# Scalar engine filler work between the embedding look-ups and the product copies, with a new source operand

A Trainium2 kernel in raw Bass, reviewed for correctness before it was run.

## The reference

~~~python
import numpy as np
import jax
import jax.numpy as jnp
def _softmax(x, axis=-1):
    return jax.nn.softmax(x, axis=axis)
def _gelu(x):
    return jax.nn.gelu(x, approximate=True)
def _silu(x):
    return jax.nn.silu(x)
def _sigmoid(x):
    return jax.nn.sigmoid(x)
def _layernorm(x, axis=-1, eps=1e-05):
    m = jnp.mean(x, axis=axis, keepdims=True)
    v = jnp.var(x, axis=axis, keepdims=True)
    return (x - m) / jnp.sqrt(v + eps)
def _scatter_add(tgt, idx, src, axis=0):
    return tgt.at[idx].add(src)
def _segment_sum(src, seg, n):
    return jax.ops.segment_sum(src, seg, n)
kernel_name = 'mk_dlrm_tower_d1_rec_r8_7f6306'
def setup_inputs(seed: int=0):
    np.random.seed(seed)
    _w = jnp.asarray
    def _rec_inputs():
        import jax
        import jax.numpy as jnp
        _tk = jax.random.key(seed)
        ids = jnp.stack([jax.random.randint(jax.random.fold_in(_tk, 200 + f), (512,), 0, v, jnp.int32) for f, v in enumerate([125000, 1000, 12500, 12500, 12500, 1250, 1000, 12500, 12500, 1250, 12500, 12500, 1250, 12500, 1000, 1250, 1250, 1250, 1000, 1000, 1000, 1000, 1000, 1250, 1250, 1250])], axis=1)
        tbl_0 = 0.05 * jax.random.normal(jax.random.fold_in(_tk, 500 + 0), (125000, 128), jnp.float32)
        tbl_1 = 0.05 * jax.random.normal(jax.random.fold_in(_tk, 500 + 1), (1000, 128), jnp.float32)
        tbl_2 = 0.05 * jax.random.normal(jax.random.fold_in(_tk, 500 + 2), (12500, 128), jnp.float32)
        tbl_3 = 0.05 * jax.random.normal(jax.random.fold_in(_tk, 500 + 3), (12500, 128), jnp.float32)
        tbl_4 = 0.05 * jax.random.normal(jax.random.fold_in(_tk, 500 + 4), (12500, 128), jnp.float32)
        tbl_5 = 0.05 * jax.random.normal(jax.random.fold_in(_tk, 500 + 5), (1250, 128), jnp.float32)
        tbl_6 = 0.05 * jax.random.normal(jax.random.fold_in(_tk, 500 + 6), (1000, 128), jnp.float32)
        tbl_7 = 0.05 * jax.random.normal(jax.random.fold_in(_tk, 500 + 7), (12500, 128), jnp.float32)
        tbl_8 = 0.05 * jax.random.normal(jax.random.fold_in(_tk, 500 + 8), (12500, 128), jnp.float32)
        tbl_9 = 0.05 * jax.random.normal(jax.random.fold_in(_tk, 500 + 9), (1250, 128), jnp.float32)
        tbl_10 = 0.05 * jax.random.normal(jax.random.fold_in(_tk, 500 + 10), (12500, 128), jnp.float32)
        tbl_11 = 0.05 * jax.random.normal(jax.random.fold_in(_tk, 500 + 11), (12500, 128), jnp.float32)
        tbl_12 = 0.05 * jax.random.normal(jax.random.fold_in(_tk, 500 + 12), (1250, 128), jnp.float32)
        tbl_13 = 0.05 * jax.random.normal(jax.random.fold_in(_tk, 500 + 13), (12500, 128), jnp.float32)
        tbl_14 = 0.05 * jax.random.normal(jax.random.fold_in(_tk, 500 + 14), (1000, 128), jnp.float32)
        tbl_15 = 0.05 * jax.random.normal(jax.random.fold_in(_tk, 500 + 15), (1250, 128), jnp.float32)
        tbl_16 = 0.05 * jax.random.normal(jax.random.fold_in(_tk, 500 + 16), (1250, 128), jnp.float32)
        tbl_17 = 0.05 * jax.random.normal(jax.random.fold_in(_tk, 500 + 17), (1250, 128), jnp.float32)
        tbl_18 = 0.05 * jax.random.normal(jax.random.fold_in(_tk, 500 + 18), (1000, 128), jnp.float32)
        tbl_19 = 0.05 * jax.random.normal(jax.random.fold_in(_tk, 500 + 19), (1000, 128), jnp.float32)
        tbl_20 = 0.05 * jax.random.normal(jax.random.fold_in(_tk, 500 + 20), (1000, 128), jnp.float32)
        tbl_21 = 0.05 * jax.random.normal(jax.random.fold_in(_tk, 500 + 21), (1000, 128), jnp.float32)
        tbl_22 = 0.05 * jax.random.normal(jax.random.fold_in(_tk, 500 + 22), (1000, 128), jnp.float32)
        tbl_23 = 0.05 * jax.random.normal(jax.random.fold_in(_tk, 500 + 23), (1250, 128), jnp.float32)
        tbl_24 = 0.05 * jax.random.normal(jax.random.fold_in(_tk, 500 + 24), (1250, 128), jnp.float32)
        tbl_25 = 0.05 * jax.random.normal(jax.random.fold_in(_tk, 500 + 25), (1250, 128), jnp.float32)
        _rk = jax.random.fold_in(_tk, 7)
        r_dense_features = -0.000520686 + 1.00062 * jax.random.normal(jax.random.fold_in(_rk, 101), (512, 128), jnp.float32)
        W_top1 = 0.0405887 * jax.random.normal(jax.random.fold_in(_tk, 801), (607, 512), jnp.float32)
        W_top2 = 0.0441942 * jax.random.normal(jax.random.fold_in(_tk, 802), (512, 256), jnp.float32)
        W_top3 = 0.0625 * jax.random.normal(jax.random.fold_in(_tk, 803), (256, 1), jnp.float32)
        b_top1 = jnp.zeros((512,), jnp.float32)
        b_top2 = jnp.zeros((256,), jnp.float32)
        return (r_dense_features, ids, tbl_0, tbl_1, tbl_2, tbl_3, tbl_4, tbl_5, tbl_6, tbl_7, tbl_8, tbl_9, tbl_10, tbl_11, tbl_12, tbl_13, tbl_14, tbl_15, tbl_16, tbl_17, tbl_18, tbl_19, tbl_20, tbl_21, tbl_22, tbl_23, tbl_24, tbl_25, W_top1, b_top1, W_top2, b_top2, W_top3)
    r_dense_features, ids, tbl_0, tbl_1, tbl_2, tbl_3, tbl_4, tbl_5, tbl_6, tbl_7, tbl_8, tbl_9, tbl_10, tbl_11, tbl_12, tbl_13, tbl_14, tbl_15, tbl_16, tbl_17, tbl_18, tbl_19, tbl_20, tbl_21, tbl_22, tbl_23, tbl_24, tbl_25, W_top1, b_top1, W_top2, b_top2, W_top3 = _rec_inputs()
    def _L0_rec_setup():
        import jax, jax.numpy as jnp
        import numpy as np
        F = 26
        N = F + 1
        _TRIU_I, _TRIU_J = np.triu_indices(N, k=1)
        key = jax.random.key(seed)
        k1, k2 = jax.random.split(key)
        B, D = (2048, 128)
        dense_features = jax.random.normal(k1, (B, D), dtype=jnp.float32)
        sparse_features = jax.random.normal(k2, (B, F, D), dtype=jnp.float32)
        return {'dense_features': dense_features, 'sparse_features': sparse_features}
    _L0_rec_all = _L0_rec_setup()
    _L0_rec_in = {k: v for k, v in _L0_rec_all.items() if k in ()}
    del _L0_rec_all
    return {'r_dense_features': r_dense_features, 'ids': ids, 'tbl_0': tbl_0, 'tbl_1': tbl_1, 'tbl_2': tbl_2, 'tbl_3': tbl_3, 'tbl_4': tbl_4, 'tbl_5': tbl_5, 'tbl_6': tbl_6, 'tbl_7': tbl_7, 'tbl_8': tbl_8, 'tbl_9': tbl_9, 'tbl_10': tbl_10, 'tbl_11': tbl_11, 'tbl_12': tbl_12, 'tbl_13': tbl_13, 'tbl_14': tbl_14, 'tbl_15': tbl_15, 'tbl_16': tbl_16, 'tbl_17': tbl_17, 'tbl_18': tbl_18, 'tbl_19': tbl_19, 'tbl_20': tbl_20, 'tbl_21': tbl_21, 'tbl_22': tbl_22, 'tbl_23': tbl_23, 'tbl_24': tbl_24, 'tbl_25': tbl_25, 'W_top1': W_top1, 'b_top1': b_top1, 'W_top2': W_top2, 'b_top2': b_top2, 'W_top3': W_top3}
def reference(r_dense_features, ids, tbl_0, tbl_1, tbl_2, tbl_3, tbl_4, tbl_5, tbl_6, tbl_7, tbl_8, tbl_9, tbl_10, tbl_11, tbl_12, tbl_13, tbl_14, tbl_15, tbl_16, tbl_17, tbl_18, tbl_19, tbl_20, tbl_21, tbl_22, tbl_23, tbl_24, tbl_25, W_top1, b_top1, W_top2, b_top2, W_top3):
    import jax
    import jax.numpy as jnp
    def _L0_rec_ref(dense_features, sparse_features):
        import jax, jax.numpy as jnp
        import numpy as np
        F = 26
        N = F + 1
        _TRIU_I, _TRIU_J = np.triu_indices(N, k=1)
        combined = jnp.concatenate([dense_features[:, None, :], sparse_features], axis=1)
        interactions = jnp.einsum('bnd,bmd->bnm', combined, combined)
        interactions_flat = interactions[:, _TRIU_I, _TRIU_J]
        return jnp.concatenate([dense_features, interactions_flat], axis=1)
    e = jnp.stack([tbl_0[ids[:, 0]], tbl_1[ids[:, 1]], tbl_2[ids[:, 2]], tbl_3[ids[:, 3]], tbl_4[ids[:, 4]], tbl_5[ids[:, 5]], tbl_6[ids[:, 6]], tbl_7[ids[:, 7]], tbl_8[ids[:, 8]], tbl_9[ids[:, 9]], tbl_10[ids[:, 10]], tbl_11[ids[:, 11]], tbl_12[ids[:, 12]], tbl_13[ids[:, 13]], tbl_14[ids[:, 14]], tbl_15[ids[:, 15]], tbl_16[ids[:, 16]], tbl_17[ids[:, 17]], tbl_18[ids[:, 18]], tbl_19[ids[:, 19]], tbl_20[ids[:, 20]], tbl_21[ids[:, 21]], tbl_22[ids[:, 22]], tbl_23[ids[:, 23]], tbl_24[ids[:, 24]], tbl_25[ids[:, 25]]], axis=1)
    z = _L0_rec_ref(r_dense_features, e)
    z = z.reshape(z.shape[0], -1)
    h = jnp.concatenate([z, r_dense_features], axis=1)
    h = jnp.maximum(h @ W_top1 + b_top1, 0.0)
    h = jnp.maximum(h @ W_top2 + b_top2, 0.0)
    y = h @ W_top3
    return y
_drawn_inputs = setup_inputs
def setup_inputs(seed=0):
    import zlib
    import numpy as np
    out = dict(_drawn_inputs(seed))
    spreads = {'b_top1': (0.0, 0.1), 'b_top2': (0.0, 0.1)}
    factors = {}
    for name, (base, spread) in spreads.items():
        noise = np.random.default_rng([zlib.crc32(name.encode()), seed]).standard_normal(out[name].shape)
        drawn = base * np.exp(spread * noise) if base else spread * noise
        out[name] = jnp.asarray(drawn.astype(out[name].dtype))
    for name, factor in factors.items():
        out[name] = (out[name] * factor).astype(out[name].dtype)
    return out
~~~

## The kernel before

This version failed with a data race:

~~~text
RaceCondition: Single-core race (core 0)
READ(vecs_t) without proper synchronization with prior op WRITE(vecs_t) which is Activation instruction #81, but this READ is only synchronized with Activation instructions through #80.
Prior Instruction I-1823 : ACT TensorCopy wait:S[hot_used]>=84 out=[dt.float32@vecs_t_set+50:[[16384, 128], [64, 256], [1, 2]]] in=[dt.float32@gram1_set:[[1024, 128], [1, 512]]]  update:S[look_out]++1
Current Instruction I-1830 : ACT Activation out=[dt.float32@distance_set+512:[[1024, 128], [1, 512]]] in=[dt.float32@vecs_t_set:[[16384, 128], [1, 512]], 0, 1, 0] func=ActivationFunctionType.Relu 
~~~

~~~python
from contextlib import ExitStack
import concourse.bass as bass
from concourse import mybir
F32 = mybir.dt.float32
I32 = mybir.dt.int32
U32 = mybir.dt.uint32
F32R = mybir.dt.float32r
ALU = mybir.AluOpType
ACT = mybir.ActivationFunctionType
P = 128
B = 512
D = 128
F = 26
N = F + 1
TILES = B // P
H1, H2 = 512, 256
QUAD = 32
QUADS = P // QUAD
BLOCKS = P // QUADS
CHUNKS = 4
FIRST_R, LAST_R = 16, 20
REPEAT = LAST_R - FIRST_R + 1
ROWS = N + REPEAT
UNDER = [(0, 0, 4, 21, ROWS), (1, 0, 4, 16, ROWS), (2, 0, 2, 25, ROWS), (2, 2, 4, 10, ROWS), (3, 0, 4, 12, ROWS)]
OVER = [(0, 0, 4, 0, 21), (1, 0, 4, 4, 21), (2, 0, 2, 8, 21), (2, 2, 4, 21, 10), (3, 0, 4, 23, 10)]
TABLE_ROWS = [125000, 1000, 12500, 12500, 12500, 1250, 1000, 12500, 12500, 1250, 12500, 12500, 1250,
              12500, 1000, 1250, 1250, 1250, 1000, 1000, 1000, 1000, 1000, 1250, 1250, 1250]
LOOKED_UP = 11
TP = 125
SPREAD = 112
by_size = sorted(range(F), key=lambda f: TABLE_ROWS[f])
LOOKUPS = by_size[:LOOKED_UP]
GATHERED = by_size[LOOKED_UP:]
SLOT_TABLE = [None] + GATHERED + LOOKUPS
TURNED = 1 + len(GATHERED)
NBLK = [TABLE_ROWS[f] // TP for f in LOOKUPS]
MAX_BLOCKS = max(NBLK)
SIZES = sorted(set(NBLK))
RAW = 3
PARTS = 2
HOT = 16
BY_SCALAR = 2
PER_COMPARE = 4
SUMS = 4
FIRST_HOT = [sum(NBLK[:j]) for j in range(LOOKED_UP)]
BY_VECTOR = [n - BY_SCALAR for n in NBLK]
assert all(TABLE_ROWS[f] % TP == 0 for f in LOOKUPS)
PER_GROUP = 4
GROUPS = [list(range(a, a + PER_GROUP)) for a in range(0, TURNED, PER_GROUP)]
assert TURNED == FIRST_R
NG = len(GROUPS)
TURNS = [(t, g) for t in range(TILES) for g in range(NG)]
QUARTERS = H1 // P
PER_BANK = QUARTERS // 2
HALVES = 2
HALF = BLOCKS // HALVES
PAIRS = P // 2
KEEP = 2
AHEAD = 1
LAST_GATE = LOOKED_UP
IDS_PARTS = [(1, 2), (2, 4), (4, LOOKED_UP)]
WEIGHTS_AFTER = 6
LAYER1 = QUARTERS * (1 + CHUNKS)
LOOK_TURNS = [(step, n) for n in range(LOOKED_UP) for step in ("look", "turn")]
TENSOR_STEPS = LOOK_TURNS + [
    ("products", 0), ("turn", 11), ("products", 1), ("turn", 12), ("layer1", 0), ("turn", 13), ("products", 2),
    ("turn", 14), ("layer1", 1), ("turn", 15), ("products", 3), ("layer2", 0), ("layer1", 2), ("layer2", 1),
    ("layer3", 0), ("layer2", 2), ("layer3", 1), ("layer1", 3), ("layer3", 2), ("layer2", 3), ("layer3", 3),
]
VECTOR_STEPS = [
    ("weights", 0), ("products", 0), ("turn", 11), ("products", 1), ("turn", 12), ("turn", 13), ("products", 2),
    ("turn", 14), ("turn", 15), ("products", 3), ("layer3", 0), ("layer3", 1), ("layer3", 2), ("layer3", 3),
]
SCALAR_STEPS = [
    ("busy", 6), ("products", 0), ("busy", 2), ("products", 1), ("layer1", 0), ("products", 2), ("layer1", 1),
    ("layer2", 0), ("products", 3), ("layer1", 2), ("layer2", 1), ("layer2", 2), ("layer1", 3), ("layer2", 3),
]
def product_rows():
    held = {}
    for k, c0, c1, m, rows in UNDER + OVER:
        for c in range(c0, c1):
            for n in range(rows):
                held[c, QUAD * k + n] = (n if n < N else n - N + FIRST_R, m + c - c0)
    where, seen = {}, set()
    for at, (n, m) in sorted(held.items()):
        if n != m and (min(n, m), max(n, m)) not in seen:
            seen.add((min(n, m), max(n, m)))
            where[at] = (n, m)
    assert len(seen) == N * (N - 1) // 2
    return where
def dlrm_tower(nc, dense, idx_rows, ids_look, tables, w1, w2, small, out):
    with ExitStack() as ctx:
        def sb(name, shape, dt=F32):
            return ctx.enter_context(nc.sbuf_tensor(name, shape, dt))
        def psum(name, shape):
            return ctx.enter_context(nc.psum_tensor(name, shape, F32))
        def sem(name):
            return ctx.enter_context(nc.semaphore(name))
        idx = sb("idx", [P, TILES, F], I32)
        dense_rows = sb("dense_rows", [P, TILES, D])
        vecs = sb("vecs", [P, KEEP, TURNED - 1, D])
        vecs_t = sb("vecs_t", [P, TILES, PAIRS, ROWS, 2])
        dense_t = sb("dense_t", [P, TILES, P])
        ident = sb("ident", [P, P])
        w1_sb = sb("w1_sb", [P, 2 + CHUNKS, H1])
        w2_sb = sb("w2_sb", [P, H1 // P, H2])
        small_sb = sb("small_sb", [P, 8])
        b1_col, b2_col, w3_col = small_sb[:, 0:4], small_sb[:, 4:6], small_sb[:, 6:8]
        prods = sb("prods", [P, 2, CHUNKS, P])
        h1 = sb("h1", [P, 2, H1 // P, P])
        h2 = sb("h2", [P, 2, H2 // P, P])
        ids_all = sb("ids_all", [P, LOOKED_UP, B], I32)
        ids_row = sb("ids_row", [1, B], I32)
        ids_row_f = sb("ids_row_f", [1, B], F32R)
        ones = sb("ones", [1, P], F32R)
        row_of = sb("row_of", [P, len(SIZES), MAX_BLOCKS])
        table = sb("table", [P, RAW, MAX_BLOCKS, D])
        table_hi = sb("table_hi", [P, PARTS, MAX_BLOCKS, D], F32R)
        table_lo = sb("table_lo", [P, PARTS, MAX_BLOCKS, D], F32R)
        one_hot = sb("one_hot", [P, HOT, B], F32R)
        distance = sb("distance", [P, BY_SCALAR, B])
        one = sb("one", [P, 1])
        warm = sb("warm", [P, 1])
        y_sb = distance[0:1, 0, :]
        turned = [psum(f"turned{i}", [P, PER_GROUP, P]) for i in range(2)]
        gram = [psum(f"gram{i}", [P, HALVES, 512]) for i in range(2)]
        gram_cols = [g[:, :, 0:N * HALF].rearrange("p h (m b) -> p h m b", b=HALF) for g in gram]
        looked_up = [g[:, h, :] for h in range(HALVES) for g in gram]
        h1_ps = [psum(f"h1_ps{i}", [P, H1 // P, P]) for i in range(2)]
        h2_ps = [turned[o][:, 0, :] for o in range(2)]
        y_ps = gram[0][0:1, 0, 0:P]
        ids_for_dve = h1_ps[0][:].rearrange("p o r -> p (o r)")
        ids_for_act = looked_up[SUMS - 1]
        rows_ps = h1_ps[1][:, 2, 0:len(SIZES) * MAX_BLOCKS].rearrange("p (i c) -> p i c", c=MAX_BLOCKS)
        idx_in = sem("idx_in")
        dense_in = sem("dense_in")
        w_in = sem("w_in")
        row_in = sem("row_in")
        ones_ok = sem("ones_ok")
        row_f_ok = sem("row_f_ok")
        ids_ps_ok = sem("ids_ps_ok")
        ids_in = [sem(f"ids_in{i}") for i in range(len(IDS_PARTS))]
        table_in = [sem(f"table_in{i}") for i in range(RAW)]
        rows_ok = sem("rows_ok")
        hi_ok = sem("hi_ok")
        lo_ok = sem("lo_ok")
        rows_ps_ok = sem("rows_ps_ok")
        one_ok = sem("one_ok")
        hot_dve = sem("hot_dve")
        hot_act = sem("hot_act")
        distance_ok = sem("distance_ok")
        hot_used = sem("hot_used")
        look_out = sem("look_out")
        gathered = [[sem(f"gathered{t}_{g}") for g in range(NG)] for t in range(TILES)]
        ident_zero = sem("ident_zero")
        ident_ok = sem("ident_ok")
        w_dense_ok = sem("w_dense_ok")
        turned_ok = sem("turned_ok")
        slots_act = sem("slots_act")
        slots_dve = sem("slots_dve")
        gram_ok = sem("gram_ok")
        prods_dve = sem("prods_dve")
        prods_act = sem("prods_act")
        h1_ok = sem("h1_ok")
        h1_out = sem("h1_out")
        h2_ok = sem("h2_ok")
        h2_out = sem("h2_out")
        y_ok = sem("y_ok")
        y_out = sem("y_out")
        stored = sem("stored")
        BY_ENGINE = (QUADS // 2) * (len(UNDER) + len(OVER))
        def looked(j):
            return FIRST_HOT[j] + NBLK[j]
        def outs(first, n):
            return sum(2 if i % NG == 0 else 1 for i in range(first, n + 1))
        def turn_is_out(engine, n):
            if n < LOOKED_UP:
                engine.wait_ge(slots_act, outs(0, n))
            else:
                engine.wait_ge(slots_dve, outs(LOOKED_UP, n))
        def load_table(engine, j):
            f = LOOKUPS[j]
            rows = tables[f].rearrange("(p c) d -> p c d", p=TP)
            if j >= RAW:
                engine.wait_ge(lo_ok, j - RAW + 1)
            for a, b in [(0, SPREAD), (SPREAD, TP)]:
                engine.dma_start(table[a:b, j % RAW, 0:NBLK[j], :], rows[a:b]).then_inc(table_in[j % RAW], 16)
        def copy_slots(engine, copy, done, n):
            t, g = TURNS[n]
            engine.wait_ge(turned_ok, n + 1)
            slots = GROUPS[g]
            src = turned[n % 2][:].rearrange("d s (r x) -> d s r x", x=2)
            if g == 0:
                copy(dense_t[:, t, :], turned[n % 2][:, 0, :]).then_inc(done, 1)
            copy(vecs_t[:, t, :, slots[0]:slots[-1] + 1, :].rearrange("d r s x -> d s r x"),
                 src[:, 0:len(slots)]).then_inc(done, 1)
        def copy_products(engine, copy, done, t, quads):
            engine.wait_ge(gram_ok, t + 1)
            if t >= 2:
                engine.wait_ge(h1_ok, 2 * (t - 1))
            def move(q, k, c0, c1, m, rows):
                src = gram_cols[t % 2][QUAD * q:QUAD * q + rows, :, m:m + c1 - c0, :]
                dst = prods[QUAD * k:QUAD * k + rows, t % 2, c0:c1, QUAD * q:QUAD * (q + 1)]
                return copy(dst.rearrange("p c (h b) -> p c h b", h=HALVES), src.rearrange("p h c b -> p c h b"))
            for q in quads:
                for part in UNDER:
                    move(q, *part).then_inc(done, 1)
            for i, q in enumerate(quads):
                for n, part in enumerate(OVER):
                    engine.wait_ge(done, BY_ENGINE * t + len(UNDER) * i + n + 1)
                    move(q, *part).then_inc(done, 1)
        block = ctx.enter_context(nc.Block())
        @block.sync
        def _(sp):
            def load_ids(i):
                a, b = IDS_PARTS[i]
                sp.dma_start(ids_all[:, a:b, :].rearrange("p j b -> p (j b)"),
                             ids_look[0:1, a * B:b * B].to_broadcast([P, (b - a) * B])).then_inc(ids_in[i], 16)
            sp.dma_start(idx[:], idx_rows).then_inc(idx_in, 16)
            sp.dma_start(ids_row[:], ids_look[0:1, 0:B]).then_inc(row_in, 16)
            load_ids(0)
            load_table(sp, 1)
            sp.dma_start(dense_rows[:], dense).then_inc(dense_in, 16)
            load_ids(1)
            load_table(sp, 2)
            load_ids(2)
            for j in range(3, LOOKED_UP):
                load_table(sp, j)
                if j == WEIGHTS_AFTER:
                    sp.dma_start(w1_sb[:], w1).then_inc(w_in, 16)
                    sp.dma_start(w2_sb[:], w2).then_inc(w_in, 16)
                    sp.dma_start(small_sb[:], small).then_inc(w_in, 16)
            sp.wait_ge(y_out, TILES)
            sp.dma_start(out.rearrange("b o -> o b"), y_sb).then_inc(stored, 16)
            sp.wait_ge(stored, 16)
        @block.gpsimd
        def _(pool):
            def gather(t, g):
                n = NG * t + g
                if n > AHEAD:
                    pool.wait_ge(turned_ok, min(n - AHEAD, LAST_GATE))
                for s in GROUPS[g]:
                    if s:
                        f = SLOT_TABLE[s]
                        nc.gpsimd.indirect_dma_start(
                            out=vecs[:, t % KEEP, s - 1, :], out_offset=None, in_=tables[f],
                            in_offset=bass.IndirectOffsetOnAxis(
                                ap=idx[:, t, f:f + 1].bitcast(U32), axis=0),
                        ).then_inc(gathered[t][g], 16)
            for i, nb in enumerate(SIZES):
                nc.gpsimd.iota(row_of[:, i, 0:nb], pattern=[[1, nb]], base=0, channel_multiplier=nb,
                               allow_small_or_imprecise_dtypes=True).then_inc(rows_ok, 1)
            nc.gpsimd.memset(ident[:], 0.0).then_inc(ident_zero, 1)
            pool.wait_ge(ident_zero, 1)
            nc.gpsimd.affine_select(out=ident[:], in_=ident[:], compare_op=ALU.not_equal, fill=1.0, base=0,
                                    pattern=[[-1, P]], channel_multiplier=1).then_inc(ident_ok, 1)
            pool.wait_ge(idx_in, 16)
            for t, g in TURNS:
                gather(t, g)
        @block.tensor
        def _(pe):
            def layer1(t, n):
                o, c = divmod(n, 1 + CHUNKS)
                if n == 0:
                    pe.wait_ge(prods_dve, BY_ENGINE * (t + 1))
                    pe.wait_ge(prods_act, BY_ENGINE * (t + 1))
                    if t == 0:
                        pe.wait_ge(w_in, 48)
                        pe.wait_ge(w_dense_ok, 1)
                if n % (LAYER1 // 2) == 0 and t >= 1:
                    pe.wait_ge(h1_out, QUARTERS * (t - 1) + o + PER_BANK)
                cols = slice(o * P, (o + 1) * P)
                to = h1_ps[o // PER_BANK][:, o % PER_BANK, :]
                if c == 0:
                    nc.tensor.matmul(to, w1_sb[:, 0, cols], dense_t[:, t, :], start=True, stop=False)
                elif n % (LAYER1 // 2) < LAYER1 // 2 - 1:
                    nc.tensor.matmul(to, w1_sb[:, 1 + c, cols], prods[:, t % 2, c - 1, :], start=False,
                                     stop=(c == CHUNKS))
                else:
                    nc.tensor.matmul(to, w1_sb[:, 1 + c, cols], prods[:, t % 2, c - 1, :], start=False,
                                     stop=True).then_inc(h1_ok, 1)
            def mlp1(t):
                for n in range(LAYER1):
                    layer1(t, n)
            def mlp2(t):
                if t >= 1:
                    pe.wait_ge(h2_out, 2 * t)
                for half in range(2):
                    for o in range(H2 // P):
                        for c in range(PER_BANK * half, PER_BANK * (half + 1)):
                            if o == 0:
                                pe.wait_ge(h1_out, QUARTERS * t + c + 1)
                            mm = nc.tensor.matmul(h2_ps[o], w2_sb[:, c, o * P:(o + 1) * P], h1[:, t % 2, c, :],
                                                  start=(c == 0), stop=(c == H1 // P - 1))
                        if half == 1:
                            mm.then_inc(h2_ok, 1)
            def mlp3(t):
                if t == 0:
                    pe.wait_ge(prods_dve, BY_ENGINE * 3)
                    pe.wait_ge(prods_act, BY_ENGINE * 3)
                if t >= 1:
                    pe.wait_ge(y_out, t)
                for c in range(H2 // P):
                    pe.wait_ge(h2_out, 2 * t + c + 1)
                    mm = nc.tensor.matmul(y_ps, w3_col[:, c:c + 1], h2[:, t % 2, c, :],
                                          start=(c == 0), stop=(c == H2 // P - 1))
                mm.then_inc(y_ok, 1)
            def turn(n):
                t, g = TURNS[n]
                slots = GROUPS[g]
                if n == 0:
                    pe.wait_ge(ident_ok, 1)
                    pe.wait_ge(dense_in, 16)
                pe.wait_ge(gathered[t][g], 16 * sum(s > 0 for s in slots))
                if n >= 2:
                    turn_is_out(pe, n - 2)
                for i, s in enumerate(slots):
                    mm = nc.tensor.transpose(turned[n % 2][:, i, :],
                                             vecs[:, t % KEEP, s - 1, :] if s else dense_rows[:, t, :], ident[:])
                mm.then_inc(turned_ok, 1)
            def look_up(j):
                if j >= SUMS:
                    pe.wait_ge(look_out, j - SUMS + 1)
                pe.wait_ge(hi_ok, j + 1)
                for c in range(NBLK[j]):
                    k = FIRST_HOT[j] + c
                    if c < BY_VECTOR[j]:
                        pe.wait_ge(hot_dve, sum(BY_VECTOR[:j]) + c + 1)
                    else:
                        pe.wait_ge(hot_act, BY_SCALAR * j + c - BY_VECTOR[j] + 1)
                    nc.tensor.matmul(looked_up[j % SUMS], table_hi[0:TP, j % PARTS, c, :], one_hot[0:TP, k % HOT, :],
                                     start=(c == 0), stop=False)
                pe.wait_ge(lo_ok, j + 1)
                for c in range(NBLK[j]):
                    k = FIRST_HOT[j] + c
                    nc.tensor.matmul(looked_up[j % SUMS], table_lo[0:TP, j % PARTS, c, :], one_hot[0:TP, k % HOT, :],
                                     start=False, stop=(c == NBLK[j] - 1)).then_inc(hot_used, 1)
            def products(t):
                turn_is_out(pe, min(NG * (t + 1), LOOKED_UP) - 1)
                turn_is_out(pe, NG * (t + 1) - 1)
                if t == 0:
                    pe.wait_ge(look_out, LOOKED_UP)
                if t >= 2:
                    pe.wait_ge(prods_dve, BY_ENGINE * (t - 1))
                    pe.wait_ge(prods_act, BY_ENGINE * (t - 1))
                for blk in range(BLOCKS):
                    for q in range(QUADS):
                        r = QUAD * q + blk
                        x = vecs_t[:, t, r // 2, :, r % 2]
                        mm = nc.tensor.matmul(
                            gram_cols[t % 2][QUAD * q:QUAD * q + ROWS, blk // HALF, :, blk % HALF],
                            x[:, 0:ROWS], x[:, 0:N], start=True, stop=True)
                mm.then_inc(gram_ok, 1)
            pe.wait_ge(ones_ok, 1)
            pe.wait_ge(row_f_ok, 1)
            for ids in (ids_for_dve, ids_for_act):
                nc.tensor.matmul(ids, ones[:], ids_row_f[:], start=True, stop=True).then_inc(ids_ps_ok, 1)
            for step, i in TENSOR_STEPS:
                if step == "turn":
                    turn(i)
                elif step == "look":
                    look_up(i)
                elif step == "products":
                    products(i)
                elif step == "layer1":
                    mlp1(i)
                elif step == "layer2":
                    mlp2(i)
                else:
                    mlp3(i)
        @block.vector
        def _(dve):
            def copy_y(t):
                dve.wait_ge(y_ok, t + 1)
                nc.vector.tensor_copy(y_sb[:, t * P:(t + 1) * P], y_ps).then_inc(y_out, 1)
            def make_one_hot(j):
                for i, (a, b) in enumerate(IDS_PARTS):
                    if j == a:
                        dve.wait_ge(ids_in[i], 16)
                if j == 0:
                    dve.wait_ge(ids_ps_ok, 1)
                c = 0
                while c < BY_VECTOR[j]:
                    k = FIRST_HOT[j] + c
                    n = min(PER_COMPARE, BY_VECTOR[j] - c, HOT - k % HOT)
                    if k + n > HOT:
                        dve.wait_ge(hot_used, k + n - HOT)
                    ids = ids_for_dve[0:TP, :].unsqueeze(1) if j == 0 else ids_all[0:TP, j:j + 1, :]
                    rows = (row_of if j == 0 else rows_ps)[0:TP, SIZES.index(NBLK[j]), c:c + n].unsqueeze(2)
                    nc.vector.tensor_tensor(one_hot[0:TP, k % HOT:k % HOT + n, :], ids.to_broadcast([TP, n, B]),
                                            rows.to_broadcast([TP, n, B]), ALU.is_equal).then_inc(hot_dve, n)
                    c += n
            def split_table(j):
                dve.wait_ge(hi_ok, j + 1)
                if j >= PARTS:
                    dve.wait_ge(hot_used, looked(j - PARTS))
                nc.vector.tensor_tensor(table_lo[0:TP, j % PARTS, 0:NBLK[j], :], table[0:TP, j % RAW, 0:NBLK[j], :],
                                        table_hi[0:TP, j % PARTS, 0:NBLK[j], :].bitcast(F32),
                                        ALU.subtract).then_inc(lo_ok, 1)
            nc.vector.memset(one[:], 1.0).then_inc(one_ok, 1)
            dve.wait_ge(one_ok, 1)
            nc.vector.tensor_copy(ones[:], one[0:1, :].to_broadcast([1, P])).then_inc(ones_ok, 1)
            dve.wait_ge(rows_ok, len(SIZES))
            for i, nb in enumerate(SIZES):
                nc.vector.tensor_copy(rows_ps[0:TP, i, 0:nb], row_of[0:TP, i, 0:nb]).then_inc(rows_ps_ok, 1)
            dve.wait_ge(rows_ps_ok, len(SIZES))
            for j in range(LOOKED_UP):
                make_one_hot(j)
                split_table(j)
            for step, i in VECTOR_STEPS:
                if step == "turn":
                    copy_slots(dve, nc.vector.tensor_copy, slots_dve, i)
                elif step == "products":
                    copy_products(dve, nc.vector.tensor_copy, prods_dve, i, [0, 1])
                elif step == "weights":
                    dve.wait_ge(w_in, 48)
                    nc.vector.tensor_tensor(w1_sb[:, 0, :], w1_sb[:, 0, :], w1_sb[:, 1, :], ALU.add)\
                        .then_inc(w_dense_ok, 1)
                else:
                    copy_y(i)
        @block.scalar
        def _(act):
            def relu1(t):
                if t == 0:
                    act.wait_ge(w_in, 48)
                if t >= 2:
                    act.wait_ge(h2_ok, 2 * (t - 1))
                for o in range(H1 // P):
                    if o % PER_BANK == 0:
                        act.wait_ge(h1_ok, 2 * t + o // PER_BANK + 1)
                    nc.scalar.activation(h1[:, t % 2, o, :], h1_ps[o // PER_BANK][:, o % PER_BANK, :], ACT.Relu,
                                         bias=b1_col[:, o:o + 1]).then_inc(h1_out, 1)
            def relu2(t):
                if t >= 2:
                    act.wait_ge(y_ok, t - 1)
                for o in range(H2 // P):
                    act.wait_ge(h2_ok, 2 * t + o + 1)
                    nc.scalar.activation(h2[:, t % 2, o, :], h2_ps[o], ACT.Relu,
                                         bias=b2_col[:, o:o + 1]).then_inc(h2_out, 1)
            def table_hi_part(j):
                act.wait_ge(table_in[j % RAW], 32 * (j // RAW + 1))
                if j >= PARTS:
                    act.wait_ge(hot_used, looked(j - PARTS))
                nc.scalar.copy(table_hi[0:TP, j % PARTS, 0:NBLK[j], :], table[0:TP, j % RAW, 0:NBLK[j], :])\
                    .then_inc(hi_ok, 1)
            def slots_of_lookup(j):
                act.wait_ge(hot_used, looked(j))
                s = TURNED + j
                again = s + N - FIRST_R if s <= LAST_R else s
                slots = vecs_t[:, :, :, s:again + 1:N - FIRST_R, :].rearrange("p t r s x -> p s (t r) x")
                sums = looked_up[j % SUMS].rearrange("p (s r x) -> p s r x", s=1, x=2)
                nc.scalar.copy(slots, sums.to_broadcast(slots.shape)).then_inc(look_out, 1)
            def make_one_hot_blocks(j):
                if j == 0:
                    act.wait_ge(rows_ok, len(SIZES))
                    act.wait_ge(ids_ps_ok, 2)
                for i, (a, b) in enumerate(IDS_PARTS):
                    if j == a:
                        act.wait_ge(ids_in[i], 16)
                for i in range(BY_SCALAR):
                    c = BY_VECTOR[j] + i
                    if j:
                        act.wait_ge(hot_act, BY_SCALAR * (j - 1) + i + 1)
                    at = row_of[0:TP, SIZES.index(NBLK[j]), c:c + 1]
                    ids = ids_all[0:TP, j, :] if j else ids_for_act[0:TP, :]
                    nc.scalar.activation(distance[0:TP, i, :], ids, ACT.Square, bias=at,
                                         scale=-1.0).then_inc(distance_ok, 1)
                for i in range(BY_SCALAR):
                    k = FIRST_HOT[j] + BY_VECTOR[j] + i
                    act.wait_ge(distance_ok, BY_SCALAR * j + i + 1)
                    if k >= HOT:
                        act.wait_ge(hot_used, k - HOT + 1)
                    nc.scalar.activation(one_hot[0:TP, k % HOT, :], distance[0:TP, i, :], ACT.Relu, bias=one[0:TP],
                                         scale=-1.0).then_inc(hot_act, 1)
            def stay_busy(n):
                for _ in range(n):
                    nc.scalar.activation(distance[:, 1, :], vecs_t[:, 0, 0:B // 64, :, :].rearrange(
                        "p r s x -> p (r s x)"), ACT.Relu)
            act.wait_ge(one_ok, 1)
            nc.scalar.activation(warm[:], one[:], ACT.Relu)
            load_table(act, 0)
            act.wait_ge(row_in, 16)
            nc.scalar.copy(ids_row_f[:], ids_row[:]).then_inc(row_f_ok, 1)
            for j in range(PARTS):
                table_hi_part(j)
                make_one_hot_blocks(j)
            for j in range(LOOKED_UP):
                slots_of_lookup(j)
                if j + PARTS < LOOKED_UP:
                    table_hi_part(j + PARTS)
                    make_one_hot_blocks(j + PARTS)
                copy_slots(act, nc.scalar.copy, slots_act, j)
            for step, t in SCALAR_STEPS:
                if step == "busy":
                    stay_busy(t)
                elif step == "products":
                    copy_products(act, nc.scalar.copy, prods_act, t, [2, 3])
                elif step == "layer1":
                    relu1(t)
                else:
                    relu2(t)
def kernel(**inputs):
    import numpy as np
    import concourse.bacc as bacc
    from concourse.bass_utils import run_bass_kernel_spmd
    nc = bacc.Bacc("TRN2", target_bir_lowering=False, num_devices=1)
    arrays = {}
    def given(name, a):
        a = np.ascontiguousarray(a)
        arrays[name] = a
        return nc.dram_tensor(name, a.shape, mybir.dt.from_np(a.dtype), kind="ExternalInput").ap()
    w = np.asarray(inputs["W_top1"])
    w1 = np.zeros((P, 2 + CHUNKS, H1), w.dtype)
    w1[:, 0] = w[0:D]
    w1[:, 1] = w[w.shape[0] - D:]
    number = {}
    for n in range(N):
        for m in range(n + 1, N):
            number[n, m] = len(number)
    feature = [0] + [1 + f for f in SLOT_TABLE[1:]]
    for (c, p), pair in product_rows().items():
        w1[p, 2 + c] = w[D + number[tuple(sorted(feature[s] for s in pair))]]
    w2 = np.asarray(inputs["W_top2"]).reshape(H1 // P, P, H2).transpose(1, 0, 2)
    cols = [np.asarray(inputs[k]).reshape(-1, P).T for k in ("b_top1", "b_top2", "W_top3")]
    ids = np.asarray(inputs["ids"])
    dense = given("dense", np.asarray(inputs["r_dense_features"]).reshape(TILES, P, D).transpose(1, 0, 2))
    idx_rows = given("idx_rows", ids.reshape(TILES, P, F).transpose(1, 0, 2))
    ids_look = given("ids_look", ids.T[LOOKUPS].reshape(1, LOOKED_UP * B))
    tables = [given(f"tbl_{f}", inputs[f"tbl_{f}"]) for f in range(F)]
    w1 = given("w1", w1)
    w2 = given("w2", w2)
    small = given("small", np.concatenate(cols, axis=1))
    out = nc.dram_tensor("y", (B, 1), F32, kind="ExternalOutput").ap()
    dlrm_tower(nc, dense, idx_rows, ids_look, tables, w1, w2, small, out)
    r = run_bass_kernel_spmd(nc, [arrays], core_ids=[0])
    return r.results[0]["y"]
~~~

## The change

The Scalar engine has idle stretches around the first product copies, and `stay_busy` fills them with dummy `Relu` activations whose results nobody uses. The earlier form read `vecs_t`, which the same engine had only just written. The new form reads the last row of `ids_all`, which arrived by DMA long before and is never rewritten. The result still goes to `distance[:, 1, :]`, scratch that is free once the last one-hot block has been made.

~~~diff
--- before.py
+++ after.py
@@ -473,10 +473,9 @@
                     nc.scalar.activation(one_hot[0:TP, k % HOT, :], distance[0:TP, i, :], ACT.Relu, bias=one[0:TP],
                                          scale=-1.0).then_inc(hot_act, 1)
             def stay_busy(n):
                 for _ in range(n):
-                    nc.scalar.activation(distance[:, 1, :], vecs_t[:, 0, 0:B // 64, :, :].rearrange(
-                        "p r s x -> p (r s x)"), ACT.Relu)
+                    nc.scalar.activation(distance[:, 1, :], ids_all[:, LOOKED_UP - 1, :], ACT.Relu)
             act.wait_ge(one_ok, 1)
             nc.scalar.activation(warm[:], one[:], ACT.Relu)
             load_table(act, 0)
             act.wait_ge(row_in, 16)
~~~

## The check

The check is the build for the chip, then a run in the instruction-level simulator with its race detector on. The run must end, and the outputs must be finite and agree with the reference within bounds. The ways it can end:

A. it passes
B. a data race: two accesses to the same memory (SBUF, PSUM or DRAM) that nothing orders, a PSUM bank conflict among them
C. a semaphore race: a wait that different increments can meet, or an increment or clear that is not ordered with a wait and can change what the wait sees
D. deadlock or hang: instructions wait on each other for ever, whether the build finds the cycle, the simulator stops, or the run times out
E. NaN or inf turns up in an output or on the way
F. wrong values: finite, but they differ from the reference by more than the check allows
G. a read of memory that was never written or still holds another tile's data, or an access out of bounds
H. the build refuses the kernel: no space, an operand or instruction that the hardware rules do not allow, or a check of the builder such as low-precision accumulation
I. the chip stops the program with an error

## The review, before the run

**New source.** `ids_all[:, LOOKED_UP - 1, :]` is row 10, in the part `(4, LOOKED_UP)`. SP loads it once, broadcast to all 128 partitions. ACT passes `act.wait_ge(ids_in[i], 16)` for that part in `make_one_hot_blocks(4)`, well before the first filler. No later instruction writes `ids_all`. The read is therefore ordered and initialised, partitions 125 to 127 included. An int32 source on ACT is already used by the `Square` activation. The reported read of `vecs_t` after `slots_of_lookup(9)` is gone.

**First filler write against older uses of `distance`.** The last `Relu` readers of `distance[0:TP, 1, :]` raise `hot_act` to 22. PE waits for that in `look_up(10)`, then raises `hot_used` to 94. ACT waits for `looked(10)` = 94 before its last slot copy, so the first filler is ordered after every earlier write and read.

**Filler against filler.** `("busy", 6)` issues six activations, all writing the same 512 columns of `distance[:, 1, :]` on 128 partitions. None carries a `then_inc`, and no wait stands between them. Filler 2 overwrites filler 1 with nothing showing that filler 1 finished.

The failure message shows that the detector does not treat ACT program order as synchronisation: an ACT read failed because ACT was only synchronised through its own #80. If write after write gets the same rule, filler 2 fails.

The kernel follows that stricter rule elsewhere. In `copy_products`, an `OVER` copy that lands on an `UNDER` copy from the same engine first waits with `engine.wait_ge(done, BY_ENGINE * t + len(UNDER) * i + n + 1)`. `make_one_hot_blocks` waits on its own `hot_act` before it overwrites `distance`. No SBUF rewrite by ACT or DVE elsewhere in the kernel is left without such a chain, so nothing shows that the detector exempts it. PE accumulation into one bank is the only unsynchronised rewrite, and it may be a special case.

On silicon the order would probably hold, since ACT is a strict FIFO, and the values are unused. The doubt concerns the detector only.

**Second burst.** `("busy", 2)` follows `products(0)`. Its ten `OVER` waits on `prods_act` observe ACT instructions later than the first burst, so its first write is covered. Its second write has the same gap.

**`y_sb`.** It is `distance[0:1, 0, :]`, columns 0 to 511 of the tensor. The fillers write columns 512 to 1023, so they do not overlap.

**PSUM sharing.**
- `h2_ps` lies in `turned`. `products(3)` waits for all of `slots_dve` before `layer2` starts.
- `y_ps` lies in `gram[0]`. `mlp3(0)` waits for 60 on both product semaphores, so the copies of t = 0 and t = 2 are finished.
- `ids_for_dve` and `rows_ps` lie in `h1_ps`. DVE's last reads precede its 20 increments for t = 0, which `layer1(0)` waits for.
- The tensors occupy 2 + 4 + 2 = 8 banks.

**Counts.** `BY_ENGINE` is 2 × 10 = 20, matching 10 `UNDER` and 10 `OVER` moves per engine and trip. `w_in` reaches 48 from three DMAs. `h1_ok` rises by 2 and `h1_out` by 4 per trip, as their waits expect. Following PE, DVE and ACT through their step lists shows no cycle. The fillers raise no semaphore and cannot shift any count.

**Reuse.** `h1`, `h2` and `prods` are rewritten at t ≥ 2 after `h2_ok`, `y_ok` and `h1_ok`. `vecs` is gated by `turned_ok`. All of these are ordered through PE.

**Numerics.** The filler result is finite (`Relu` of ids below 1250) and unread. The change does not touch the path to `y`.

**Least trusted place.** The loop `for _ in range(n)` in `stay_busy`, whose trips share one destination without a semaphore.

Chances: A 0.39, B 0.54, C 0.01, D 0.01, E 0.01, F 0.01, G 0.01, H 0.01, I 0.01.

Forecast: B

## The result

The version failed with a data race.

~~~text
RaceCondition: Single-core race (core 0)
WRITE(distance) without proper synchronization with prior op WRITE(distance) which is Activation instruction #85, but this WRITE is only synchronized with Activation instructions through #80.
Prior Instruction I-1830 : ACT Activation out=[dt.float32@distance_set+512:[[1024, 128], [1, 512]]] in=[dt.int32@ids_all_set+5120:[[5632, 128], [1, 512]], 0, 1, 0] func=ActivationFunctionType.Relu 
Current Instruction I-1831 : ACT Activation out=[dt.float32@distance_set+512:[[1024, 128], [1, 512]]] in=[dt.int32@ids_all_set+5120:[[5632, 128], [1, 512]], 0, 1, 0] func=ActivationFunctionType.Relu 
~~~

## The repair

A later version passed the same check. Against the failing version:

~~~diff
--- before.py
+++ after.py
@@ -72,7 +72,7 @@
     ("turn", 14), ("turn", 15), ("products", 3), ("layer3", 0), ("layer3", 1), ("layer3", 2), ("layer3", 3),
 ]
 SCALAR_STEPS = [
-    ("busy", 6), ("products", 0), ("busy", 2), ("products", 1), ("layer1", 0), ("products", 2), ("layer1", 1),
+    ("busy", range(6)), ("products", 0), ("busy", range(6, 8)), ("products", 1), ("layer1", 0), ("products", 2), ("layer1", 1),
     ("layer2", 0), ("products", 3), ("layer1", 2), ("layer2", 1), ("layer2", 2), ("layer1", 3), ("layer2", 3),
 ]
 def product_rows():
@@ -472,9 +472,11 @@
                         act.wait_ge(hot_used, k - HOT + 1)
                     nc.scalar.activation(one_hot[0:TP, k % HOT, :], distance[0:TP, i, :], ACT.Relu, bias=one[0:TP],
                                          scale=-1.0).then_inc(hot_act, 1)
-            def stay_busy(n):
-                for _ in range(n):
-                    nc.scalar.activation(distance[:, 1, :], ids_all[:, LOOKED_UP - 1, :], ACT.Relu)
+            def stay_busy(ks):
+                for k in ks:
+                    part = (table_hi, table_lo)[k // 4]
+                    nc.scalar.activation(part[:, k % 2, k // 2 % 2 * 4:k // 2 % 2 * 4 + 4, :],
+                                         ids_all[:, LOOKED_UP - 1, :].rearrange("p (c d) -> p c d", c=4), ACT.Relu)
             act.wait_ge(one_ok, 1)
             nc.scalar.activation(warm[:], one[:], ACT.Relu)
             load_table(act, 0)
~~~

## Why

**The fault.** The failing lines are these:

`for _ in range(n):`
`nc.scalar.activation(distance[:, 1, :], ids_all[:, LOOKED_UP - 1, :], ACT.Relu)`

Every trip writes the same 512 columns of `distance`. No trip has a `then_inc`, and no wait stands between trips. The detector does not count program order on ACT as synchronisation, so the second write is unordered with the first.

**The numbers.** The look-ups use eight tables of 8 blocks and three of 10, so `looked(9)` is 84 and `looked(10)` is 94. In the earlier message, I-1823 waits for `hot_used` of 84 and writes at offset 50, which is slot 25. It is therefore the copy of `slots_of_lookup(9)`, and that message calls the write it made Activation #81.

The ACT instructions around it count out as follows:

- #79 and #80 are the two copies of `copy_slots` for turn 8, where `g == 0`.
- #81 is `slots_of_lookup(9)`.
- #82 is the single copy of turn 9.
- #83 is `slots_of_lookup(10)`.
- #84 is the single copy of turn 10.
- #85 is the first filler, I-1830.
- I-1831 is the second filler.

**Why "through #80".** The last wait on ACT before the fillers is in `copy_slots` for turn 10: `engine.wait_ge(turned_ok, n + 1)`, with a value of 11. PE reaches 11 only after `turn(10)` has run `turn_is_out(pe, n - 2)`, which waits for the copies of turn 8, #79 and #80. ACT therefore knows of its own work through #80. The first filler passes because the earlier uses of `distance`, in `make_one_hot_blocks(10)`, come before #79. The second filler needs #85 and is refused.

The version before already had this destination and loop. Its run was refused at I-1830, on the read of `vecs_t`, so I-1831 was never judged. The change cured that read and exposed the write.

**The repair.** Two edits work together. `("busy", range(6))` and `("busy", range(6, 8))` give each filler its own number from 0 to 7. `stay_busy(ks)` turns that number into a destination:

- `k // 4` picks `table_hi` or `table_lo`.
- `k % 2` picks the part.
- `k // 2 % 2 * 4` picks blocks 0 to 3 or 4 to 7.

The eight regions are disjoint and fit inside the 10 blocks, so no filler overwrites another. The `rearrange` of the source only shapes 512 elements as 4 by 128.

The new destinations are free. PE reads `table_hi` and `table_lo` in `look_up(10)`, after waiting for `hi_ok` and `lo_ok` of 11. Its last matmul brings `hot_used` to 94, which ACT waits for in `slots_of_lookup(10)`. DVE's reads of `table_hi` come before its `lo_ok` increments, so the same chain covers them. Nothing reads either tensor afterwards.

This is a cure: the conflicting accesses no longer exist. It adds no synchronisation and relies on the existing chain above.

**Not settled.** The failing run stopped in the first burst, so the second burst was not judged. By the code, its second write had the same gap. A semaphore wait between each filler and the next is a possible alternative, not run.

## On a chip

Harm on a chip is not to be expected: every filler writes the same bytes from the same unchanged row, and no later line reads `distance[:, 1, :]`, so any order of landing leaves the same contents and the output untouched. This rests on the code; no run on a chip is shown.

## The review in hindsight

The review named the fault, its pair of instructions and the letter. The step that decided it was "Filler against filler", which saw that the six activations share a destination with no `then_inc` and no wait. It then read the earlier message as proof that ACT program order does not count. The tool's message confirms both, and the first filler passed as the review had argued.

One point was left open. The review kept 0.39 for a pass on the doubt whether a write over a write gets the same rule as a read after a write. The wait it quoted in `copy_products`, which guards a write over a write, suggested that it does without proving it; the one in `make_one_hot_blocks` directly guards a write after a read.

For silicon it leaned on the strict FIFO of ACT and noted that the values are unused. The Trainium skill, "ScalarE: Activation LUTs", says that back-to-back activations overlap by about 93 ns, so queue order alone does not settle when writes land. The second ground is the firmer one, and the code adds that all the fillers write identical bytes.

## What to carry to other kernels

When a race is cured by replacing one operand, check the instruction's other operands against every earlier access too, because an earlier report can hide the next one. A loop of dummy instructions on the Scalar engine still races with itself in the detector if every trip writes the same bytes with no wait or explicit drain between trips. Give each trip its own dead region, and show by a semaphore chain that the region's last readers and writers are done.
